# A change to a kernel

A Trainium2 kernel in Tile for eight cores. Each change is traced through the code before it is run; then its result is given, and at the end why.

## The inputs

From the reference program:

~~~python
kernel_name = 'mk_conv_seq_d2_conv_nchw512_r2_df1198'
~~~

The reference program's inputs, by name, type and shape, before any split over the cores:

~~~text
x: bfloat16 [4, 256, 32, 32]
L0_conv_wq: bfloat16 [256, 256]
L0_conv_wk: bfloat16 [256, 256]
L0_conv_wv: bfloat16 [256, 256]
L0_conv_dw_kernel: bfloat16 [768, 1, 5, 5]
L0_conv_pw_kernel: bfloat16 [768, 8, 1, 1]
L0_conv_proj_kernel: bfloat16 [256, 512, 1, 1]
L0_conv_bn_gamma: bfloat16 [256]
L0_conv_bn_beta: bfloat16 [256]
L0_conv_bn_mean: bfloat16 [256]
L0_conv_bn_var: bfloat16 [256]
L1_conv_f_w: bfloat16 [256, 256]
L1_conv_f_b: bfloat16 [256]
L1_conv_g_w: bfloat16 [256, 256]
L1_conv_g_b: bfloat16 [256]
L1_conv_h_w: bfloat16 [256, 256]
L1_conv_h_b: bfloat16 [256]
L1_conv_o_w: bfloat16 [256, 256]
L1_conv_o_b: bfloat16 [256]
~~~

## The kernel

This version passes the check below.

~~~python
import ml_dtypes
import numpy as np
from concourse import bass, mybir
from concourse.kernels.custom_comms.operand import DstId, remote_transfer
from concourse.libnrt import PhysicalAddress, get_dma_mask_from_physical, logical_to_physical_core_id
BF = mybir.dt.bfloat16
F32 = mybir.dt.float32
AF = mybir.ActivationFunctionType
ALU = mybir.AluOpType
AX = mybir.AxisListType
POOL = mybir.EngineType.Pool
G8 = [list(range(8))]
BN_EPS = 1e-5
NORM_EPS = 1e-5
ATT_EPS = 1e-15
NT = 8
NG = 4
def input_shard_spec():
    return {
        "x": (("core_a", "core_b"), None, None, None),
        "L0_conv_wk": ("hbm", None),
        "L0_conv_dw_kernel": ("hbm", None, None, None),
        "L0_conv_pw_kernel": ("hbm", None, None, None),
    }
def phys(arm, rank):
    lg = arm.logical - arm.logical % 8 + rank
    return logical_to_physical_core_id(lg, arm.node_id_4, trn_type="TRN2")
def route(arm, rank):
    ph = phys(arm, rank)
    return PhysicalAddress.from_phys(ph), get_dma_mask_from_physical(phys(arm, arm.logical % 8), ph)
def mask_to_zero(arm, rank):
    return get_dma_mask_from_physical(phys(arm, rank), phys(arm, 0))
def first_engines(mask, n):
    es = [e for e in range(16) if mask >> e & 1][:n]
    return sum(1 << e for e in es)
def const_table():
    p = np.arange(128)
    ident = np.eye(128)
    mask8 = (p[:, None] // 8 == p[None, :] // 8)
    fold = (p[:, None] % 32 == np.arange(32)[None, :])
    mask32 = ((p[:, None] % 32) // 8 == np.arange(32)[None, :] // 8)
    e = np.arange(33)
    maskb = (p[:, None, None] // 32 == np.arange(4)[None, :, None]) & ((e[None, None, :] == 32) | ((p[:, None, None] % 32) // 8 == e[None, None, :] // 8))
    rep = (p[:, None] % 32 == p[None, :] % 32)
    return np.concatenate([ident, mask8, fold, mask32, maskb.reshape(128, 132), rep], axis=1).astype(ml_dtypes.bfloat16)
def kernel(tc, ins, outs):
    nc = tc.nc
    pid = nc.partition_id()
    half = pid & 1
    with (
        tc.sbuf_pool(name="sb", bufs=1) as sb,
        tc.sbuf_pool(name="wk", bufs=2) as wkp,
        tc.psum_pool(name="pd", bufs=2) as pd,
        tc.psum_pool(name="pg", bufs=4) as pg,
        tc.manual_schedule(),
    ):
        body(tc, nc, pid, half, ins, outs[0], sb, wkp, pd, pg)
def body(tc, nc, pid, half, ins, out, sb, wkp, pd, pg):
    def T(shape, name, dt=BF):
        return sb.tile(shape, dt, name=name)
    def D2():
        return pd.tile([128, 2, 512], F32, name="d2", tag="d2")
    def B1(shape=(128, 512), dt=F32):
        return pg.tile(list(shape), dt, name="b1", tag="b1")
    mm = nc.tensor.matmul
    act = nc.scalar.activation
    V = nc.vector
    w5 = T([128, 5, 256], "w5")
    xs = T([128, 2, 1024], "xs")
    cst = T([128, 580], "cst")
    dw = T([128, 3, 25], "dw")
    pw = T([128, 3, 8], "pw")
    tab = nc.inline_tensor(const_table(), name="ctab")
    xv = ins["x"][0].rearrange("(t p) h w -> p t (h w)", p=128)
    dwv = ins["L0_conv_dw_kernel"].rearrange("(h t d) o a b -> t h d (o a b)", t=3, d=8)
    pwv = ins["L0_conv_pw_kernel"].rearrange("(h t d) i a b -> t h d (i a b)", t=3, d=8)
    nc.sync.dma_start(out=w5[:, 0:2, :], in_=ins["L0_conv_wq"].rearrange("(s p) c -> p s c", p=128))
    nc.scalar.dma_start(out=cst[:], in_=tab[:, :])
    nc.sync.dma_start(out=w5[:, 2, :], in_=ins["L0_conv_wk"][:, :])
    nc.scalar.dma_start(out=w5[:, 3:5, :], in_=ins["L0_conv_wv"].rearrange("(s p) c -> p s c", p=128))
    nc.gpsimd.dma_start(out=pw[:, 1, :], in_=pwv[1])
    nc.gpsimd.dma_start(out=dw[:, 1, :], in_=dwv[1])
    nc.sync.dma_start(out=xs[:, 0, :], in_=xv[:, 0, :])
    nc.scalar.dma_start(out=xs[:, 1, :], in_=xv[:, 1, :])
    for t in (2, 0):
        nc.sync.dma_start(out=pw[:, t, :], in_=pwv[t])
        nc.sync.dma_start(out=dw[:, t, :], in_=dwv[t])
    nc.scalar.preload_act_table_set("natural_log_exp_and_others")
    wn = {}
    for k in ("f", "g", "h", "o"):
        wn[k] = T([128, 2, 256], "w_" + k)
        nc.sync.dma_start(out=wn[k][:], in_=ins[f"L1_conv_{k}_w"].rearrange("(t p) c -> p t c", p=128))
    projn = T([128, 2, 512], "projn")
    nc.sync.dma_start(out=projn[:], in_=ins["L0_conv_proj_kernel"].rearrange("(t p) k a b -> p t (k a b)", p=128))
    vec = {}
    for k in ("L0_conv_bn_var", "L0_conv_bn_gamma", "L0_conv_bn_mean", "L0_conv_bn_beta", "L1_conv_f_b", "L1_conv_h_b", "L1_conv_o_b"):
        vec[k] = T([128, 2], "v_" + k)
        nc.sync.dma_start(out=vec[k][:], in_=ins[k].rearrange("(t p) -> p t", p=128))
    ident = cst[:, 0:128]
    mask8 = cst[:, 128:256]
    fold = cst[:, 256:288]
    mask32 = cst[:, 288:320]
    maskb = cst[:, 320:452].rearrange("p (c m) -> p c m", m=33)
    rep = cst[:, 452:580]
    eps_bn = T([128, 1], "eps_bn", F32)
    eps_at = T([128, 1], "eps_at", F32)
    warm = T([128, 512], "warm")
    V.memset(warm[:], 0.0)
    V.memset(eps_bn[:], BN_EPS)
    V.memset(eps_at[:], ATT_EPS)
    pads = [T([128, 36, 2, 18], f"pad{t}") for t in range(3)]
    W = [T([128, 6, 6, 2, 2, 32], f"W{t}") for t in range(3)]
    VT = T([128, NT, 129], "VT")
    VTc = T([128, 8, 4, 33], "VTc")
    PO = nc.gpsimd
    def clear(t):
        PO.memset(W[t][:, 5, :, 0, :, :], 0.0)
        PO.memset(W[t][:, 0, :, 1, :, :], 0.0)
        PO.memset(W[t][:, :, 5, :, 0, :], 0.0)
        PO.memset(W[t][:, :, 0, :, 1, :], 0.0)
        PO.memset(pads[t][:, 0:2, :, :], 0.0)
        PO.memset(pads[t][:, 34:36, :, :], 0.0)
        PO.memset(pads[t][:, :, :, 0:1], 0.0)
        PO.memset(pads[t][:, :, :, 17:18], 0.0)
    clear(1)
    clear(2)
    clear(0)
    PO.memset(VT[:, :, 128:129], 1.0)
    PO.memset(VTc[:, :, :, 32:33], 1.0)
    wps = B1()
    for _ in range(8):
        mm(wps[:], warm[:, 0:128], warm[:], start=True, stop=True)
    WT = T([128, 2, 3, 128], "WT")
    for ct in range(2):
        tp = B1((128, 1024), BF)
        for s in range(5):
            nc.tensor.transpose(tp[:, s * 128:(s + 1) * 128], w5[:, s, ct * 128:(ct + 1) * 128], ident)
        V.tensor_copy(
            WT[:, ct, :, :].rearrange("p t (h d) -> p t h d", d=8),
            tp[:, bass.ds(half * 256, 384)].rearrange("p (h t d) -> p t h d", t=3, d=8),
        )
    pwf = T([128, 3, 16, 8], "pwf")
    pwT = T([128, 3, 32], "pwT")
    def pointwise(t):
        V.tensor_tensor(
            pwf[:, t, :, :],
            pw[:, t, :].unsqueeze(1).to_broadcast([128, 16, 8]),
            mask8.rearrange("p (g c) -> p g c", c=8),
            ALU.mult,
        )
        pwp = B1()
        mm(pwp[:, 0:32], pwf[:, t, :, :].rearrange("p g c -> p (g c)"), fold, start=True, stop=True)
        V.tensor_copy(pwT[:, t, :], pwp[:, 0:32])
    def phase(t, py, px):
        return W[t][:, py:py + 5, px:px + 5, py, px, :]
    def taps(t, engs):
        V.tensor_tensor(
            phase(t, 0, 0),
            dw[:, t, :].rearrange("p (a b) -> p a b", b=5).unsqueeze(3).to_broadcast([128, 5, 5, 32]),
            pwT[:, t, :].unsqueeze(1).unsqueeze(1).to_broadcast([128, 5, 5, 32]),
            ALU.mult,
        )
        for i, e in enumerate(engs):
            dst = phase(t, (i + 1) // 2, (i + 1) % 2)
            if e == "a":
                act(dst, phase(t, 0, 0), AF.Copy)
            elif e == "v":
                V.tensor_copy(dst, phase(t, 0, 0))
            else:
                PO.tensor_copy(dst, phase(t, 0, 0))
    qr = T([128, 1024], "qr")
    def qkv(t):
        for h in range(2):
            ps = B1()
            for ct in range(2):
                mm(ps[:], WT[:, ct, t, :], xs[:, ct, h * 512:(h + 1) * 512], start=ct == 0, stop=ct == 1)
            act(pads[t][:, 2 + 16 * h:18 + 16 * h, :, 1:17], ps[:].rearrange("p (a x b) -> p a b x", x=16, b=2), AF.Copy)
            if t == 0:
                act(qr[:, h * 512:(h + 1) * 512], ps[:], AF.Relu)
    def conv(t, acc, lo, hi):
        for k in range(lo, hi):
            iy, ix = divmod(k, 6)
            for r in range(4):
                mm(
                    acc[r // 2][:, r % 2, 0:256],
                    W[t][32 * r:32 * r + 32, iy, ix, :, :, :].rearrange("p a b m -> p (a b m)"),
                    pads[t][32 * r:32 * r + 32, iy:iy + 31:2, ix % 2, ix // 2:ix // 2 + 16],
                    start=k == 0,
                    stop=k == 35,
                )
    pointwise(1)
    taps(1, "vva")
    qkv(1)
    pointwise(2)
    pointwise(0)
    qkv(2)
    taps(2, "pva")
    qkv(0)
    KT = T([128, NT, 128], "KT")
    for n2 in range(NT // 2):
        ps = B1()
        for i in range(2):
            nt = 2 * n2 + i
            for ct in range(2):
                mm(ps[:, i * 256:(i + 1) * 256], xs[:, ct, nt * 128:(nt + 1) * 128],
                   WT[:, ct, 1:3, :].rearrange("p t m -> p (t m)"), start=ct == 0, stop=ct == 1)
        psv = ps[:].rearrange("p (i m) -> p i m", i=2)
        V.tensor_scalar(KT[:, 2 * n2:2 * n2 + 2, :], psv[:, :, 0:128], 0.0, None, ALU.max)
        act(VT[:, 2 * n2:2 * n2 + 2, 0:128], psv[:, :, 128:256], AF.Copy)
    taps(0, "pva")
    kacc = [D2(), D2()]
    conv(1, kacc, 0, 36)
    kc = T([128, 4, 256], "kc")
    act(kc[:, 0:2, :], kacc[0][:, :, 0:256], AF.Relu)
    V.tensor_scalar(kc[:, 2:4, :], kacc[1][:, :, 0:256], 0.0, None, ALU.max)
    sps = B1()
    for nt in range(NT):
        mm(sps[:, 0:129], KT[:, nt, :], VT[:, nt, :], start=nt == 0, stop=nt == NT - 1)
    Sm = T([128, 128], "Sm")
    Sk = T([128, 128], "Sk")
    ksum = T([128, 1], "ksum", F32)
    V.tensor_copy(ksum[:], sps[:, 128:129])
    V.tensor_tensor(Sm[:], sps[:, 0:128], mask8, ALU.mult)
    V.tensor_scalar(Sk[:], mask8, ksum[:], None, ALU.mult)
    Aw = T([128, 2, 256], "Aw")
    aps = B1()
    for ct in range(2):
        for ot in range(2):
            mm(aps[:, ct * 256:(ct + 1) * 256], wn["f"][:, ot, ct * 128:(ct + 1) * 128], wn["g"][:, ot, :], start=ot == 0, stop=ot == 1)
    act(Aw[:].rearrange("p t m -> p (t m)"), aps[:], AF.Copy)
    vacc = [D2(), D2()]
    conv(2, vacc, 0, 36)
    vc = T([128, 4, 256], "vc")
    act(vc[:, 0:2, :], vacc[0][:, :, 0:256], AF.Copy)
    V.tensor_copy(vc[:, 2:4, :], vacc[1][:, :, 0:256])
    raw_mine = T([128, 1024], "raw_mine")
    lnd = T([128, 1024], "lnd", F32)
    rden = T([128, 1024], "rden")
    nps = []
    for h in range(2):
        sl = slice(h * 512, (h + 1) * 512)
        dps = B1()
        mm(dps[:], Sk[:], qr[:, sl], start=True, stop=True)
        act(lnd[:, sl], dps[:], AF.Ln, bias=eps_at[:])
        act(rden[:, sl], lnd[:, sl], AF.Exp, scale=-1.0)
        nps.append(B1())
        mm(nps[h][:], Sm[:], qr[:, sl], start=True, stop=True)
        V.tensor_tensor(raw_mine[:, sl], nps[h][:], rden[:, sl], ALU.mult)
    def tokens(src, evac):
        tp = B1((128, 1024), BF)
        for r in range(4):
            for j in range(2):
                i = 2 * r + j
                nc.tensor.transpose(tp[:, i * 128:(i + 1) * 128], src[:, r, j * 128:(j + 1) * 128], ident)
        evac(tp)
    KTc = T([128, 8, 128], "KTc")
    tokens(kc, lambda tp: V.tensor_copy(KTc[:].rearrange("p i m -> p (i m)"), tp[:]))
    qacc = [D2(), D2()]
    conv(0, qacc, 0, 12)
    tokens(vc, lambda tp: V.tensor_copy(VTc[:, :, :, 0:32], tp[:].rearrange("p (i c m) -> p i c m", i=8, c=4)))
    lnv = T([128, 2], "lnv", F32)
    inv = T([128, 2], "inv", F32)
    shift = T([128, 2], "shift", F32)
    act(lnv[:], vec["L0_conv_bn_var"][:], AF.Ln, bias=eps_bn[:])
    act(inv[:], lnv[:], AF.Exp, scale=-0.5)
    V.tensor_tensor(inv[:], inv[:], vec["L0_conv_bn_gamma"][:], ALU.mult)
    V.tensor_tensor(shift[:], inv[:], vec["L0_conv_bn_mean"][:], ALU.mult)
    V.tensor_tensor(shift[:], vec["L0_conv_bn_beta"][:], shift[:], ALU.subtract)
    projs = T([128, 2, 512], "projs")
    projT = T([128, 4, 256], "projT")
    for cot in range(2):
        V.tensor_scalar(projs[:, cot, :], projn[:, cot, :], inv[:, cot:cot + 1], None, ALU.mult)
    conv(0, qacc, 12, 20)
    scp = [B1(), B1()]
    for r in range(4):
        for j in range(2):
            mm(scp[r // 2][:, (r % 2) * 132:(r % 2) * 132 + 132], KTc[:, 2 * r + j, :],
               VTc[:, 2 * r + j, :, :].rearrange("p c m -> p (c m)"), start=j == 0, stop=j == 1)
    scm = T([128, 4, 4, 33], "scm")
    for k in range(2):
        V.tensor_tensor(scm[:, 2 * k:2 * k + 2, :, :], scp[k][:, 0:264].rearrange("p (r c m) -> p r c m", r=2, c=4),
                        maskb.unsqueeze(1).to_broadcast([128, 2, 4, 33]), ALU.mult)
    conv(0, qacc, 20, 28)
    ppt = B1((128, 1024), BF)
    for cot in range(2):
        for kt in range(4):
            nc.tensor.transpose(ppt[:, kt * 256 + cot * 128:kt * 256 + cot * 128 + 128], projs[:, cot, kt * 128:(kt + 1) * 128], ident)
    act(projT[:].rearrange("p k m -> p (k m)"), ppt[:], AF.Copy)
    scf = B1()
    for c in range(4):
        mm(scf[:, 0:132], rep, scm[:, :, c, :], start=c == 0, stop=c == 3)
    Smc = T([128, 4, 32], "Smc")
    Skc = T([128, 4, 32], "Skc")
    scv = scf[:, 0:132].rearrange("p (r m) -> p r m", r=4)
    V.tensor_tensor(Skc[:], scv[:, :, 32:33].to_broadcast([128, 4, 32]), mask32.unsqueeze(1).to_broadcast([128, 4, 32]), ALU.mult)
    V.tensor_copy(Smc[:], scv[:, :, 0:32])
    conv(0, qacc, 28, 36)
    qc = T([128, 4, 256], "qc")
    act(qc[:, 0:2, :], qacc[0][:, :, 0:256], AF.Relu)
    V.tensor_scalar(qc[:, 2:4, :], qacc[1][:, :, 0:256], 0.0, None, ALU.max)
    owT = T([128, 2, 256], "owT")
    otp = B1((128, 1024), BF)
    for cot in range(2):
        for kt in range(2):
            nc.tensor.transpose(otp[:, kt * 256 + cot * 128:kt * 256 + cot * 128 + 128], wn["o"][:, cot, kt * 128:(kt + 1) * 128], ident)
    act(owT[:].rearrange("p t m -> p (t m)"), otp[:, 0:512], AF.Copy)
    rawall = T([128, 2, 1024], "rawall")
    convall = [T([128, 2, 512], f"convall{h}") for h in range(2)]
    outb = [T([128, 8, 256], f"outb{g}") for g in range(4)]
    conv_mine = [T([128, 512], f"conv_mine{h}") for h in range(2)]
    with tc.collective(
        replica_groups=G8,
        shared_outs=[rawall[:]] + [c[:] for c in convall] + [o[:] for o in outb],
        sems=7,
    ) as cc:
        def pair_send(sem, src, dst):
            for arm in tc.SwitchCoreId([POOL], n=512):
                r = arm.logical % 8
                pa_s, ms = route(arm, r)
                pa_p, mp = route(arm, r ^ 1)
                es = first_engines(ms, 8)
                ep = first_engines(mp & ~es, 8)
                cc.remote_dma_fused([
                    remote_transfer(dst_ids=[DstId(pa_s.rid, pa_s.pnc)], dma_engine_mask=es, remote_sem=sem.sem, src=src, dst=dst[:, r % 2, :]),
                    remote_transfer(dst_ids=[DstId(pa_p.rid, pa_p.pnc)], dma_engine_mask=ep, remote_sem=sem.sem, src=src, dst=dst[:, r % 2, :]),
                ])
        pair_send(cc.sems[0], raw_mine[:], rawall)
        cc.wait_inc(cc.sems[0], 16, acquire=[rawall[:]])
        nd = [D2(), D2()]
        lnc = T([128, 2, 512], "lnc", F32)
        rdc = T([128, 2, 512], "rdc")
        for h in range(2):
            for S, o in ((Skc, 256), (Smc, 0)):
                for c in (2 * h, 2 * h + 1):
                    for r in range(4):
                        mm(nd[h][32 * r:32 * r + 32, c % 2, o:o + 256], S[32 * c:32 * c + 32, r, :], qc[32 * c:32 * c + 32, r, :], start=True, stop=True)
            act(lnc[:, h, :].rearrange("p (a b) -> p a b", a=2), nd[h][:, :, 256:512], AF.Ln, bias=eps_at[:])
            act(rdc[:, h, :], lnc[:, h, :], AF.Exp, scale=-1.0)
            V.tensor_tensor(conv_mine[h][:].rearrange("p (y x b) -> p b y x", x=16, b=2),
                            nd[h][:, :, 0:256].rearrange("p b (y x) -> p b y x", x=16),
                            rdc[:, h, :].rearrange("p (b y x) -> p b y x", b=2, x=16), ALU.mult)
            pair_send(cc.sems[1 + h], conv_mine[h][:], convall[h])
        for h in range(2):
            cc.wait_inc(cc.sems[1 + h], 16, acquire=[convall[h][:]])
        ohT = T([128, 2, 256], "ohT")
        ohp = B1()
        for ct in range(2):
            for kt in range(2):
                mm(ohp[:, ct * 256:(ct + 1) * 256], wn["h"][:, kt, ct * 128:(ct + 1) * 128], owT[:, kt, :], start=kt == 0, stop=kt == 1)
        act(ohT[:].rearrange("p t m -> p (t m)"), ohp[:], AF.Copy)
        svp = B1()
        for t in range(2):
            for kt in range(2):
                mm(svp[:, t:t + 1], wn["g"][:, kt, t * 128:(t + 1) * 128], vec["L1_conv_f_b"][:, kt:kt + 1], start=kt == 0, stop=kt == 1)
        for t in range(2):
            for kt in range(2):
                mm(svp[:, 2 + t:3 + t], owT[:, kt, t * 128:(t + 1) * 128], vec["L1_conv_h_b"][:, kt:kt + 1], start=kt == 0, stop=kt == 1)
        gfb = T([128, 2], "gfb", F32)
        obias = T([128, 2], "obias", F32)
        V.tensor_copy(gfb[:], svp[:, 0:2])
        V.tensor_tensor(obias[:], svp[:, 2:4], vec["L1_conv_o_b"][:], ALU.add)
        y = T([128, 2, 1024], "y")
        st = T([128, 2, 2, 6], "st", F32)
        mv = T([128, 2, 2], "mv", F32)
        rstd = T([128, 2], "rstd", F32)
        nmu = T([128, 2], "nmu")
        yp = [[B1(), B1()], [B1(), B1()]]
        def rows(ap, h):
            return ap.rearrange("p (y b x) -> p y b x", b=2, x=32)[:, :, h, :]
        for h in range(2):
            for cot in range(2):
                cs = slice(cot * 128, (cot + 1) * 128)
                mm(yp[h][cot][:], ident, rows(xs[:, cot, :], h), start=True, stop=False)
                for j in range(2):
                    mm(yp[h][cot][:], projT[:, j, cs], rows(rawall[:, j, :], h), start=False, stop=False)
        for h in range(2):
            for cot in range(2):
                cs = slice(cot * 128, (cot + 1) * 128)
                for j in range(2):
                    mm(yp[h][cot][:], projT[:, 2 + j, cs], convall[h][:, j, :], start=False, stop=j == 1)
                act(rows(y[:, cot, :], h), yp[h][cot][:].rearrange("p (y x) -> p y x", x=32), AF.Identity, bias=shift[:, cot:cot + 1])
                V.bn_stats(st[:, cot, h, :], yp[h][cot][:])
        for cot in range(2):
            V.bn_aggr(mv[:, cot, :], st[:, cot, :, :].rearrange("p a b -> p (a b)"))
        act(rstd[:], mv[:, :, 1], AF.Ln, bias=eps_bn[:])
        act(rstd[:], rstd[:], AF.Exp, scale=-0.5)
        V.tensor_tensor(mv[:, :, 0], mv[:, :, 0], shift[:], ALU.add)
        As = T([128, 2, 256], "As")
        for ct in range(2):
            V.tensor_scalar(As[:, ct, :], Aw[:, ct, :], rstd[:, ct:ct + 1], None, ALU.mult)
        V.tensor_tensor(nmu[:], mv[:, :, 0], rstd[:], ALU.mult)
        yob = T([128, 2, 512], "yob")
        for t in range(2):
            PO.tensor_scalar(yob[:, t, :], y[:, t, bass.ds(half * 512, 512)], obias[:, t:t + 1], None, ALU.add)
        ZT = T([128, NT, 256], "ZT")
        def values(n2):
            zp = B1()
            for i in range(2):
                nt = 2 * n2 + i
                for ct in range(2):
                    mm(zp[:, i * 256:(i + 1) * 256], y[:, ct, nt * 128:(nt + 1) * 128], ohT[:, ct, :], start=ct == 0, stop=ct == 1)
            act(ZT[:, 2 * n2:2 * n2 + 2, :].rearrange("p i m -> p (i m)"), zp[:], AF.Copy)
        values(0)
        values(1)
        bps = B1()
        U = T([128, 2, 512], "U")
        bb = T([128, 2], "bb", F32)
        ups = [B1(), B1()]
        for t in range(2):
            for ct in range(2):
                mm(ups[t][:], As[:, ct, t * 128:(t + 1) * 128], y[:, ct, bass.ds(half * 512, 512)], start=ct == 0, stop=ct == 1)
        for t in range(2):
            for ct in range(2):
                mm(bps[:, t:t + 1], Aw[:, ct, t * 128:(t + 1) * 128], nmu[:, ct:ct + 1], start=ct == 0, stop=ct == 1)
        V.tensor_tensor(bb[:], gfb[:], bps[:, 0:2], ALU.subtract)
        for t in range(2):
            V.tensor_scalar(U[:, t, :], ups[t][:], bb[:, t:t + 1], rstd[:, t:t + 1], ALU.add, ALU.mult)
        def energy(g):
            ep = D2()
            for h in range(2):
                for ct in range(2):
                    mm(ep[:, h, :], U[:, ct, g * 128:(g + 1) * 128], y[:, ct, h * 512:(h + 1) * 512], start=ct == 0, stop=ct == 1)
            nmx = wkp.tile([128, 1], F32, name="nmx")
            V.tensor_reduce(nmx[:], ep[:], AX.XY, ALU.max, negate=True)
            P = wkp.tile([128, 1024], BF, name="P")
            ss = wkp.tile([128, 1], F32, name="ss")
            act(P[:], ep[:].rearrange("p a b -> p (a b)"), AF.Exp, bias=nmx[:], accum_out=ss[:])
            return P, ss
        PT = [T([128, NT, 2, 128], f"PT{q}") for q in range(2)]
        def weights(g, P, ss):
            V.reciprocal(ss[:], ss[:])
            V.tensor_scalar(P[:], P[:], ss[:], None, ALU.mult)
            ptp = B1((128, 1024), BF)
            for nt in range(NT):
                nc.tensor.transpose(ptp[:, nt * 128:(nt + 1) * 128], P[:, nt * 128:(nt + 1) * 128], ident)
            V.tensor_copy(PT[g // 2][:, :, g % 2, :], ptp[:].rearrange("p (n m) -> p n m", n=NT))
        def result(q):
            for t in range(2):
                fp = B1()
                for nt in range(NT):
                    mm(fp[:, 0:256], ZT[:, nt, t * 128:(t + 1) * 128], PT[q][:, nt, :, :].rearrange("p g m -> p (g m)"), start=nt == 0, stop=nt == NT - 1)
                res = T([128, 256], f"res{q}{t}")
                V.tensor_tensor(res[:], fp[:, 0:256], yob[:, t, q * 256:(q + 1) * 256], ALU.add)
                i = 2 * q + t
                for arm in tc.SwitchCoreId([POOL], n=512):
                    r = arm.logical % 8
                    pa, m = route(arm, 0)
                    cc.remote_dma_fused([remote_transfer(dst_ids=[DstId(pa.rid, pa.pnc)], dma_engine_mask=m, remote_sem=cc.sems[3 + i].sem,
                                                         src=res[:], dst=outb[i][:, r, :])])
                    if r == 0:
                        cc.wait_inc(cc.sems[3 + i], sum(bin(mask_to_zero(arm, q)).count("1") for q in range(8)), acquire=[outb[i][:]])
        e0 = energy(0)
        e1 = energy(1)
        values(2)
        values(3)
        weights(0, *e0)
        e2 = energy(2)
        weights(1, *e1)
        result(0)
        e3 = energy(3)
        weights(2, *e2)
        weights(3, *e3)
        result(1)
    ov = out.rearrange("b (t p) h w -> p b t (h w)", p=128)
    with tc.If(pid == 0):
        for q in range(2):
            for t in range(2):
                for jj in range(2):
                    eng = nc.sync if jj == 0 else nc.scalar
                    eng.dma_start(
                        out=ov[:, :, t, jj * 512 + q * 256:jj * 512 + q * 256 + 256],
                        in_=outb[2 * q + t][:].rearrange("p (b j) m -> p b j m", j=2)[:, :, jj, :],
                    )
~~~

## The check

Each version is built for the chip and then run in the instruction-level simulator with its race detector on. The run must end, and the outputs must be finite and agree with the reference within bounds. A version can fail by a data race, a semaphore race, a deadlock, NaN or inf, wrong values, a read of memory that it has not written, or a refusal by the build. The simulator fills memory that was never written with NaN and refuses most reads of bytes that still belong to an earlier tile. Tile gives a tile its slot at its first write; tiles of one tag take their slots in the order in which the code first writes them, while other ready work may be reordered; a deadlock over slots is found when the kernel is built.

## Change 1, to the kernel above

~~~diff
--- before.py
+++ after.py
@@ -75,17 +75,18 @@
     dwv = ins["L0_conv_dw_kernel"].rearrange("(h t d) o a b -> t h d (o a b)", t=3, d=8)
     pwv = ins["L0_conv_pw_kernel"].rearrange("(h t d) i a b -> t h d (i a b)", t=3, d=8)
     nc.sync.dma_start(out=w5[:, 0:2, :], in_=ins["L0_conv_wq"].rearrange("(s p) c -> p s c", p=128))
-    nc.scalar.dma_start(out=cst[:], in_=tab[:, :])
+    nc.scalar.dma_start(out=cst[:, 0:288], in_=tab[:, 0:288])
+    nc.gpsimd.dma_start(out=pw[:, 1, :], in_=pwv[1])
+    nc.gpsimd.dma_start(out=dw[:, 1, :], in_=dwv[1])
     nc.sync.dma_start(out=w5[:, 2, :], in_=ins["L0_conv_wk"][:, :])
     nc.scalar.dma_start(out=w5[:, 3:5, :], in_=ins["L0_conv_wv"].rearrange("(s p) c -> p s c", p=128))
-    nc.gpsimd.dma_start(out=pw[:, 1, :], in_=pwv[1])
-    nc.gpsimd.dma_start(out=dw[:, 1, :], in_=dwv[1])
-    nc.sync.dma_start(out=xs[:, 0, :], in_=xv[:, 0, :])
-    nc.scalar.dma_start(out=xs[:, 1, :], in_=xv[:, 1, :])
+    nc.sync.dma_start(out=xs[:, :, 0:512], in_=xv[:, :, 0:512])
+    nc.scalar.dma_start(out=xs[:, :, 512:1024], in_=xv[:, :, 512:1024])
     for t in (2, 0):
         nc.sync.dma_start(out=pw[:, t, :], in_=pwv[t])
         nc.sync.dma_start(out=dw[:, t, :], in_=dwv[t])
     nc.scalar.preload_act_table_set("natural_log_exp_and_others")
+    nc.sync.dma_start(out=cst[:, 288:580], in_=tab[:, 288:580])
     wn = {}
     for k in ("f", "g", "h", "o"):
         wn[k] = T([128, 2, 256], "w_" + k)
@@ -113,32 +114,20 @@
     VT = T([128, NT, 129], "VT")
     VTc = T([128, 8, 4, 33], "VTc")
     PO = nc.gpsimd
-    def clear(t):
-        PO.memset(W[t][:, 5, :, 0, :, :], 0.0)
-        PO.memset(W[t][:, 0, :, 1, :, :], 0.0)
-        PO.memset(W[t][:, :, 5, :, 0, :], 0.0)
-        PO.memset(W[t][:, :, 0, :, 1, :], 0.0)
-        PO.memset(pads[t][:, 0:2, :, :], 0.0)
-        PO.memset(pads[t][:, 34:36, :, :], 0.0)
-        PO.memset(pads[t][:, :, :, 0:1], 0.0)
-        PO.memset(pads[t][:, :, :, 17:18], 0.0)
-    clear(1)
-    clear(2)
-    clear(0)
-    PO.memset(VT[:, :, 128:129], 1.0)
-    PO.memset(VTc[:, :, :, 32:33], 1.0)
+    def clear(t, e):
+        e.memset(W[t][:, 5, :, 0, :, :], 0.0)
+        e.memset(W[t][:, 0, :, 1, :, :], 0.0)
+        e.memset(W[t][:, :, 5, :, 0, :], 0.0)
+        e.memset(W[t][:, :, 0, :, 1, :], 0.0)
+        e.memset(pads[t][:, 0:2, :, :], 0.0)
+        e.memset(pads[t][:, 34:36, :, :], 0.0)
+        e.memset(pads[t][:, :, :, 0:1], 0.0)
+        e.memset(pads[t][:, :, :, 17:18], 0.0)
+    clear(1, V)
+    clear(2, PO)
     wps = B1()
     for _ in range(8):
         mm(wps[:], warm[:, 0:128], warm[:], start=True, stop=True)
-    WT = T([128, 2, 3, 128], "WT")
-    for ct in range(2):
-        tp = B1((128, 1024), BF)
-        for s in range(5):
-            nc.tensor.transpose(tp[:, s * 128:(s + 1) * 128], w5[:, s, ct * 128:(ct + 1) * 128], ident)
-        V.tensor_copy(
-            WT[:, ct, :, :].rearrange("p t (h d) -> p t h d", d=8),
-            tp[:, bass.ds(half * 256, 384)].rearrange("p (h t d) -> p t h d", t=3, d=8),
-        )
     pwf = T([128, 3, 16, 8], "pwf")
     pwT = T([128, 3, 32], "pwT")
     def pointwise(t):
@@ -169,12 +158,17 @@
             else:
                 PO.tensor_copy(dst, phase(t, 0, 0))
     qr = T([128, 1024], "qr")
-    def qkv(t):
+    def qkv(t, engs):
         for h in range(2):
             ps = B1()
             for ct in range(2):
                 mm(ps[:], WT[:, ct, t, :], xs[:, ct, h * 512:(h + 1) * 512], start=ct == 0, stop=ct == 1)
-            act(pads[t][:, 2 + 16 * h:18 + 16 * h, :, 1:17], ps[:].rearrange("p (a x b) -> p a b x", x=16, b=2), AF.Copy)
+            dst = pads[t][:, 2 + 16 * h:18 + 16 * h, :, 1:17]
+            src = ps[:].rearrange("p (a x b) -> p a b x", x=16, b=2)
+            if engs[h] == "a":
+                act(dst, src, AF.Copy)
+            else:
+                V.tensor_copy(dst, src)
             if t == 0:
                 act(qr[:, h * 512:(h + 1) * 512], ps[:], AF.Relu)
     def conv(t, acc, lo, hi):
@@ -189,30 +183,47 @@
                     stop=k == 35,
                 )
     pointwise(1)
-    taps(1, "vva")
-    qkv(1)
+    taps(1, "vvp")
+    clear(0, PO)
+    PO.memset(VT[:, :, 128:129], 1.0)
+    PO.memset(VTc[:, :, :, 32:33], 1.0)
+    WT = T([128, 2, 3, 128], "WT")
+    for ct in range(2):
+        tp = B1((128, 1024), BF)
+        for s in range(5):
+            nc.tensor.transpose(tp[:, s * 128:(s + 1) * 128], w5[:, s, ct * 128:(ct + 1) * 128], ident)
+        act(
+            WT[:, ct, :, :].rearrange("p t (h d) -> p t h d", d=8),
+            tp[:, bass.ds(half * 256, 384)].rearrange("p (h t d) -> p t h d", t=3, d=8),
+            AF.Copy,
+        )
+    for _ in range(3):
+        mm(wps[:], warm[:, 0:128], warm[:], start=True, stop=True)
+    qkv(1, "av")
+    qkv(2, "aa")
+    qkv(0, "aa")
+    kacc = [D2(), D2()]
+    conv(1, kacc, 0, 6)
     pointwise(2)
     pointwise(0)
-    qkv(2)
     taps(2, "pva")
-    qkv(0)
-    KT = T([128, NT, 128], "KT")
-    for n2 in range(NT // 2):
-        ps = B1()
-        for i in range(2):
-            nt = 2 * n2 + i
-            for ct in range(2):
-                mm(ps[:, i * 256:(i + 1) * 256], xs[:, ct, nt * 128:(nt + 1) * 128],
-                   WT[:, ct, 1:3, :].rearrange("p t m -> p (t m)"), start=ct == 0, stop=ct == 1)
-        psv = ps[:].rearrange("p (i m) -> p i m", i=2)
-        V.tensor_scalar(KT[:, 2 * n2:2 * n2 + 2, :], psv[:, :, 0:128], 0.0, None, ALU.max)
-        act(VT[:, 2 * n2:2 * n2 + 2, 0:128], psv[:, :, 128:256], AF.Copy)
-    taps(0, "pva")
-    kacc = [D2(), D2()]
-    conv(1, kacc, 0, 36)
+    conv(1, kacc, 6, 36)
     kc = T([128, 4, 256], "kc")
     act(kc[:, 0:2, :], kacc[0][:, :, 0:256], AF.Relu)
     V.tensor_scalar(kc[:, 2:4, :], kacc[1][:, :, 0:256], 0.0, None, ALU.max)
+    KT = T([128, NT, 128], "KT")
+    for n4 in range(2):
+        kp, vp = B1(), B1()
+        for ps, t in ((kp, 1), (vp, 2)):
+            for i in range(4):
+                nt = 4 * n4 + i
+                for ct in range(2):
+                    mm(ps[:, i * 128:(i + 1) * 128], xs[:, ct, nt * 128:(nt + 1) * 128], WT[:, ct, t, :], start=ct == 0, stop=ct == 1)
+        V.tensor_scalar(KT[:, 4 * n4:4 * n4 + 4, :], kp[:].rearrange("p (i m) -> p i m", i=4), 0.0, None, ALU.max)
+        act(VT[:, 4 * n4:4 * n4 + 4, 0:128], vp[:].rearrange("p (i m) -> p i m", i=4), AF.Copy)
+    taps(0, "pva")
+    vacc = [D2(), D2()]
+    conv(2, vacc, 0, 12)
     sps = B1()
     for nt in range(NT):
         mm(sps[:, 0:129], KT[:, nt, :], VT[:, nt, :], start=nt == 0, stop=nt == NT - 1)
@@ -222,14 +233,7 @@
     V.tensor_copy(ksum[:], sps[:, 128:129])
     V.tensor_tensor(Sm[:], sps[:, 0:128], mask8, ALU.mult)
     V.tensor_scalar(Sk[:], mask8, ksum[:], None, ALU.mult)
-    Aw = T([128, 2, 256], "Aw")
-    aps = B1()
-    for ct in range(2):
-        for ot in range(2):
-            mm(aps[:, ct * 256:(ct + 1) * 256], wn["f"][:, ot, ct * 128:(ct + 1) * 128], wn["g"][:, ot, :], start=ot == 0, stop=ot == 1)
-    act(Aw[:].rearrange("p t m -> p (t m)"), aps[:], AF.Copy)
-    vacc = [D2(), D2()]
-    conv(2, vacc, 0, 36)
+    conv(2, vacc, 12, 36)
     vc = T([128, 4, 256], "vc")
     act(vc[:, 0:2, :], vacc[0][:, :, 0:256], AF.Copy)
     V.tensor_copy(vc[:, 2:4, :], vacc[1][:, :, 0:256])
@@ -298,12 +302,18 @@
     qc = T([128, 4, 256], "qc")
     act(qc[:, 0:2, :], qacc[0][:, :, 0:256], AF.Relu)
     V.tensor_scalar(qc[:, 2:4, :], qacc[1][:, :, 0:256], 0.0, None, ALU.max)
+    Aw = T([128, 2, 256], "Aw")
+    aps = B1()
+    for ct in range(2):
+        for ot in range(2):
+            mm(aps[:, ct * 256:(ct + 1) * 256], wn["f"][:, ot, ct * 128:(ct + 1) * 128], wn["g"][:, ot, :], start=ot == 0, stop=ot == 1)
+    V.tensor_copy(Aw[:].rearrange("p t m -> p (t m)"), aps[:])
     owT = T([128, 2, 256], "owT")
     otp = B1((128, 1024), BF)
     for cot in range(2):
         for kt in range(2):
             nc.tensor.transpose(otp[:, kt * 256 + cot * 128:kt * 256 + cot * 128 + 128], wn["o"][:, cot, kt * 128:(kt + 1) * 128], ident)
-    act(owT[:].rearrange("p t m -> p (t m)"), otp[:, 0:512], AF.Copy)
+    V.tensor_copy(owT[:].rearrange("p t m -> p (t m)"), otp[:, 0:512])
     rawall = T([128, 2, 1024], "rawall")
     convall = [T([128, 2, 512], f"convall{h}") for h in range(2)]
     outb = [T([128, 8, 256], f"outb{g}") for g in range(4)]
@@ -334,20 +344,20 @@
                 for c in (2 * h, 2 * h + 1):
                     for r in range(4):
                         mm(nd[h][32 * r:32 * r + 32, c % 2, o:o + 256], S[32 * c:32 * c + 32, r, :], qc[32 * c:32 * c + 32, r, :], start=True, stop=True)
+        def finish(h):
             act(lnc[:, h, :].rearrange("p (a b) -> p a b", a=2), nd[h][:, :, 256:512], AF.Ln, bias=eps_at[:])
             act(rdc[:, h, :], lnc[:, h, :], AF.Exp, scale=-1.0)
             V.tensor_tensor(conv_mine[h][:].rearrange("p (y x b) -> p b y x", x=16, b=2),
                             nd[h][:, :, 0:256].rearrange("p b (y x) -> p b y x", x=16),
                             rdc[:, h, :].rearrange("p (b y x) -> p b y x", b=2, x=16), ALU.mult)
             pair_send(cc.sems[1 + h], conv_mine[h][:], convall[h])
-        for h in range(2):
-            cc.wait_inc(cc.sems[1 + h], 16, acquire=[convall[h][:]])
         ohT = T([128, 2, 256], "ohT")
         ohp = B1()
         for ct in range(2):
             for kt in range(2):
                 mm(ohp[:, ct * 256:(ct + 1) * 256], wn["h"][:, kt, ct * 128:(ct + 1) * 128], owT[:, kt, :], start=kt == 0, stop=kt == 1)
-        act(ohT[:].rearrange("p t m -> p (t m)"), ohp[:], AF.Copy)
+        finish(0)
+        V.tensor_copy(ohT[:].rearrange("p t m -> p (t m)"), ohp[:])
         svp = B1()
         for t in range(2):
             for kt in range(2):
@@ -359,6 +369,9 @@
         obias = T([128, 2], "obias", F32)
         V.tensor_copy(gfb[:], svp[:, 0:2])
         V.tensor_tensor(obias[:], svp[:, 2:4], vec["L1_conv_o_b"][:], ALU.add)
+        finish(1)
+        for h in range(2):
+            cc.wait_inc(cc.sems[1 + h], 16, acquire=[convall[h][:]])
         y = T([128, 2, 1024], "y")
         st = T([128, 2, 2, 6], "st", F32)
         mv = T([128, 2, 2], "mv", F32)
@@ -385,10 +398,10 @@
         act(rstd[:], mv[:, :, 1], AF.Ln, bias=eps_bn[:])
         act(rstd[:], rstd[:], AF.Exp, scale=-0.5)
         V.tensor_tensor(mv[:, :, 0], mv[:, :, 0], shift[:], ALU.add)
+        V.tensor_tensor(nmu[:], mv[:, :, 0], rstd[:], ALU.mult)
         As = T([128, 2, 256], "As")
         for ct in range(2):
             V.tensor_scalar(As[:, ct, :], Aw[:, ct, :], rstd[:, ct:ct + 1], None, ALU.mult)
-        V.tensor_tensor(nmu[:], mv[:, :, 0], rstd[:], ALU.mult)
         yob = T([128, 2, 512], "yob")
         for t in range(2):
             PO.tensor_scalar(yob[:, t, :], y[:, t, bass.ds(half * 512, 512)], obias[:, t:t + 1], None, ALU.add)
@@ -400,67 +413,84 @@
                 for ct in range(2):
                     mm(zp[:, i * 256:(i + 1) * 256], y[:, ct, nt * 128:(nt + 1) * 128], ohT[:, ct, :], start=ct == 0, stop=ct == 1)
             act(ZT[:, 2 * n2:2 * n2 + 2, :].rearrange("p i m -> p (i m)"), zp[:], AF.Copy)
-        values(0)
-        values(1)
+        for n2 in range(4):
+            values(n2)
         bps = B1()
         U = T([128, 2, 512], "U")
         bb = T([128, 2], "bb", F32)
+        bbr = T([128, 2], "bbr", F32)
+        for t in range(2):
+            for ct in range(2):
+                mm(bps[:, t:t + 1], Aw[:, ct, t * 128:(t + 1) * 128], nmu[:, ct:ct + 1], start=ct == 0, stop=ct == 1)
+        V.tensor_tensor(bb[:], gfb[:], bps[:, 0:2], ALU.subtract)
+        V.tensor_tensor(bbr[:], bb[:], rstd[:], ALU.mult)
         ups = [B1(), B1()]
         for t in range(2):
             for ct in range(2):
                 mm(ups[t][:], As[:, ct, t * 128:(t + 1) * 128], y[:, ct, bass.ds(half * 512, 512)], start=ct == 0, stop=ct == 1)
-        for t in range(2):
-            for ct in range(2):
-                mm(bps[:, t:t + 1], Aw[:, ct, t * 128:(t + 1) * 128], nmu[:, ct:ct + 1], start=ct == 0, stop=ct == 1)
-        V.tensor_tensor(bb[:], gfb[:], bps[:, 0:2], ALU.subtract)
-        for t in range(2):
-            V.tensor_scalar(U[:, t, :], ups[t][:], bb[:, t:t + 1], rstd[:, t:t + 1], ALU.add, ALU.mult)
+        for k in range(2):
+            ks = slice(k * 256, (k + 1) * 256)
+            act(U[:, 0, ks], ups[0][:, ks], AF.Identity, bias=bbr[:, 0:1], scale=rstd[:, 0:1])
+            V.tensor_scalar(U[:, 1, ks], ups[1][:, ks], bb[:, 1:2], rstd[:, 1:2], ALU.add, ALU.mult)
         def energy(g):
             ep = D2()
             for h in range(2):
                 for ct in range(2):
                     mm(ep[:, h, :], U[:, ct, g * 128:(g + 1) * 128], y[:, ct, h * 512:(h + 1) * 512], start=ct == 0, stop=ct == 1)
+            mx = wkp.tile([128, 2], F32, name="mx")
             nmx = wkp.tile([128, 1], F32, name="nmx")
-            V.tensor_reduce(nmx[:], ep[:], AX.XY, ALU.max, negate=True)
+            for h in range(2):
+                V.tensor_reduce(mx[:, h:h + 1], ep[:, h, :], AX.X, ALU.max)
+            V.tensor_reduce(nmx[:], mx[:], AX.X, ALU.max, negate=True)
             P = wkp.tile([128, 1024], BF, name="P")
             ss = wkp.tile([128, 1], F32, name="ss")
             act(P[:], ep[:].rearrange("p a b -> p (a b)"), AF.Exp, bias=nmx[:], accum_out=ss[:])
             return P, ss
-        PT = [T([128, NT, 2, 128], f"PT{q}") for q in range(2)]
-        def weights(g, P, ss):
+        def weights(P, ss):
             V.reciprocal(ss[:], ss[:])
-            V.tensor_scalar(P[:], P[:], ss[:], None, ALU.mult)
+            diag = wkp.tile([128, 128], BF, name="diag")
+            V.tensor_scalar(diag[:], ident, ss[:], None, ALU.mult)
             ptp = B1((128, 1024), BF)
+            PT = wkp.tile([128, 1024], BF, name="PT")
             for nt in range(NT):
-                nc.tensor.transpose(ptp[:, nt * 128:(nt + 1) * 128], P[:, nt * 128:(nt + 1) * 128], ident)
-            V.tensor_copy(PT[g // 2][:, :, g % 2, :], ptp[:].rearrange("p (n m) -> p n m", n=NT))
-        def result(q):
+                mm(ptp[:, nt * 128:(nt + 1) * 128], P[:, nt * 128:(nt + 1) * 128], diag[:], start=True, stop=True)
+            V.tensor_copy(PT[:, 0:512], ptp[:, 0:512])
+            act(PT[:, 512:1024], ptp[:, 512:1024], AF.Copy)
+            return PT
+        fps = {}
+        def result(g, PT):
+            q = g // 2
+            if g % 2 == 0:
+                fps[q] = [B1(), B1()]
             for t in range(2):
-                fp = B1()
+                fp = fps[q][t]
                 for nt in range(NT):
-                    mm(fp[:, 0:256], ZT[:, nt, t * 128:(t + 1) * 128], PT[q][:, nt, :, :].rearrange("p g m -> p (g m)"), start=nt == 0, stop=nt == NT - 1)
-                res = T([128, 256], f"res{q}{t}")
-                V.tensor_tensor(res[:], fp[:, 0:256], yob[:, t, q * 256:(q + 1) * 256], ALU.add)
-                i = 2 * q + t
-                for arm in tc.SwitchCoreId([POOL], n=512):
-                    r = arm.logical % 8
-                    pa, m = route(arm, 0)
-                    cc.remote_dma_fused([remote_transfer(dst_ids=[DstId(pa.rid, pa.pnc)], dma_engine_mask=m, remote_sem=cc.sems[3 + i].sem,
-                                                         src=res[:], dst=outb[i][:, r, :])])
-                    if r == 0:
-                        cc.wait_inc(cc.sems[3 + i], sum(bin(mask_to_zero(arm, q)).count("1") for q in range(8)), acquire=[outb[i][:]])
+                    mm(fp[:, (g % 2) * 128:(g % 2) * 128 + 128], ZT[:, nt, t * 128:(t + 1) * 128], PT[:, nt * 128:(nt + 1) * 128], start=nt == 0, stop=nt == NT - 1)
+                if g % 2:
+                    send(q, t, fp)
+        def send(q, t, fp):
+            i = 2 * q + t
+            res = T([128, 256], f"res{i}")
+            V.tensor_tensor(res[:], fp[:, 0:256], yob[:, t, q * 256:(q + 1) * 256], ALU.add)
+            for arm in tc.SwitchCoreId([POOL], n=512):
+                r = arm.logical % 8
+                pa, m = route(arm, 0)
+                cc.remote_dma_fused([remote_transfer(dst_ids=[DstId(pa.rid, pa.pnc)], dma_engine_mask=m, remote_sem=cc.sems[3 + i].sem,
+                                                     src=res[:], dst=outb[i][:, r, :])])
+                if r == 0:
+                    cc.wait_inc(cc.sems[3 + i], sum(bin(mask_to_zero(arm, k)).count("1") for k in range(8)), acquire=[outb[i][:]])
         e0 = energy(0)
         e1 = energy(1)
-        values(2)
-        values(3)
-        weights(0, *e0)
+        p0 = weights(*e0)
         e2 = energy(2)
-        weights(1, *e1)
-        result(0)
+        p1 = weights(*e1)
         e3 = energy(3)
-        weights(2, *e2)
-        weights(3, *e3)
-        result(1)
+        result(0, p0)
+        result(1, p1)
+        p2 = weights(*e2)
+        result(2, p2)
+        p3 = weights(*e3)
+        result(3, p3)
     ov = out.rearrange("b (t p) h w -> p b t (h w)", p=128)
     with tc.If(pid == 0):
         for q in range(2):
~~~

### Trace

1. The hunks in order.
 - Loads: `cst` is split into columns 0:288 (scalar) and 288:580 (sync), `xs` is split by columns instead of by channel tile, and the `pw`/`dw` loads on gpsimd move earlier.
 - `clear(t, e)` takes an engine: V for 1, Pool for 2, and Pool for 0 later with the VT/VTc memsets. The `WT` block moves after `taps(1)` and is evacuated by ACT.
 - `qkv` takes engine letters.
 - `wps` gets three later matmuls, all `qkv` calls come early, `conv(1)` is split 6/30, KT/VT use two B1 tiles per four tokens, and `conv(2)` is split 12/24.
 - `Aw` moves after `qc`, and `Aw`, `owT` and `ohT` are evacuated on V.
 - `finish(h)` is separated from the `nd` matmuls, and the waits on `sems[1+h]` follow `finish(1)`.
 - `nmu` moves up, all `values` run early, `bbr` is added, and U is split between ACT and V.
 - `energy` reduces in two halves (`mx`).
 - `weights` uses `diag` matmuls into `ptp` and a `wkp` tile `PT`. `result`/`send` accumulate per g in `fps`.

2. Split loads. `cst[:, 0:288]` covers ident (0:128), mask8 (128:256) and fold (256:288), which are the early users. mask32, maskb and rep lie in 288:580, loaded by `nc.sync.dma_start(out=cst[:, 288:580], ...)` before any of their readers in the text. The two `xs` DMAs cover columns 0:512 and 512:1024 for both channel tiles, so the union is whole. Tile derives the waits from the accessed ranges. Closed.

3. Is padding or weight data read unwritten? `clear(1, V)` precedes `taps(1)` and `qkv(1)`. `clear(2, PO)` is also early. `clear(0, PO)` stands before `qkv(0)`, `taps(0)` and `conv(0)`. Interior columns 1:17 of rows 2:34 come from `qkv`, with h=0 writing 2:18 and h=1 writing 18:34. The frame is 0:2, 34:36, column 0 and column 17. W phases fill `py:py+5`, `px:px+5`, and the remaining index (5 for parity 0, 0 for parity 1) is memset. `VT[:, :, 128:129]` and VTc column 32 are memset before `sps` and `scp`. All bytes have a writer.

4. Early PSUM slots: does the late use of `wps` deadlock tag b1 with bufs=4? First writes run `wps` (1), `pwp` of pointwise(1) (2), `tp` ct=0 (3), `tp` ct=1 (4). Then the three extra matmuls finish `wps`. The first `qkv(1)` tile needs a fifth allocation: `pwp` has been consumed by the copy into `pwT`, and `wps` is done before it in PE order. No cycle. Pool d2 has two slots of two banks and b1 four banks, eight in total.

5. Does `act(WT..., tp[:, bass.ds(half * 256, 384)]...)` reach outside? half=0 gives 0:384 and half=1 gives 256:640, while five transposes write 0:640. ScalarE may read bf16 PSUM at an element-aligned start. It closes on bounds.

6. Convolutions and KT. `kacc` takes both d2 slots at `conv(1, kacc, 0, 6)`. No other D2 is written until `vacc`, after `kc` reads `kacc`. Start is k==0 and stop is k==35, so the split leaves the group open in its own banks: r uses acc r//2, bank r%2. For KT, n4=0 covers nt 0..3, n4=1 covers nt 4..7. In `kp` each 128-column group finishes its ct=0,1 pair before the next `start=True`, so clearing the bank's bits harms no open sum. `vacc` follows `kc`; `taps(2)` precedes `conv(2)`; `taps(0)` precedes `conv(0)`. Values are unchanged.

7. `Aw` is written by `V.tensor_copy` before `As` and `bps` read it. `owT` and `ohT` likewise precede their readers. `finish(0)` and `finish(1)` read `nd` after both matmul loops. Each send uses its own `sems[1+h]`, and both `cc.wait_inc` calls with 16 follow both sends. Does each core still send before it waits? Yes: `finish(1)` calls `pair_send` ahead of the wait loop. No circular wait.

8. U. The old form is (ups+bb)*rstd. The ACT form is `scale=rstd`, `bias=bbr` with bbr = bb*rstd, equal algebraically. `bb` comes from `bps`, now before `ups`. `nmu` is written after `mv` is shifted, before `bps`. Columns ks 0:256 and 256:512 cover all of U for t=0 (ACT) and t=1 (V), in different `ups` tiles. Closed.

9. `energy`: `mx[:, h:h+1]` is written for h=0,1, then the negated maximum of both is taken. It is the same value as the XY reduction. Slots of P and ss: e0 and e1 fill two, `weights(*e0)` comes before energy(2), and `weights(*e1)` before energy(3). Closed.

10. `weights` arithmetic: `mm(ptp block, P block, diag)` computes P_block.T @ diag, so element [m,q] is P[q,m]*ss[q]. That is the transposed, normalised weight. Correct in value.

11. Is the output of that instruction legal? `ptp = B1((128, 1024), BF)` declares a bfloat16 PSUM tile. The old writer was `nc.tensor.transpose(ptp[...], P[...], ident)`. The new one is `mm(ptp[:, nt * 128:(nt + 1) * 128], P[...], diag[:], start=True, stop=True)`, and `mm = nc.tensor.matmul`, an ordinary matmul with no transpose argument. The Trainium skill's PSUM page states that on TRN2 TensorE writes fp32 out, except transposes, which write the input dtype uncast; bf16 output of a non-transpose matmul is listed for the later chip only. `diag` is scaled, not the identity, and the call is not the transpose mode. The operand thus breaks a trn2 hardware rule at nt=0 of the first `weights(*e0)`. A 1024-column fp32 tile would be 4 KiB, over one bank, so bf16 is what makes the tile fit its single bank. Every other `mm` destination (`wps`, `ps`, `kp`, `vp`, `sps`, `aps`, `ohp`, `svp`, `zp`, `bps`, `ups`, `fp`) uses the F32 default; all other BF tiles (`tp`, `ppt`, `otp`) are written by transposes. The finding stands.

12. Remaining places. `V.tensor_copy(PT[:, 0:512], ptp[:, 0:512])` and the ACT copy of 512:1024 read one bank from two engines; Tile serialises same-bank pairs within a tensor, so no collision. `PT` has two slots: p0 and p1 are read by result(0) and result(1) before p2 is written. `fps[1]` holds two b1 slots while weights(e3) takes one, three of four. In `fp`, g even fills 0:128 to its stop before g odd starts 128:256, so cleared bits do no harm. `send` has a distinct `res{i}` and `sems[3+i]` for i=0..3.

13. Weighing: data flow, slots and semaphores close everywhere. The one fault is the bf16 destination of a plain matmul, independent of schedule and met when the kernel is built. The printed lines do not show the builder's own check, so some chance remains that it lets the operand through, in which case the values would be right. The forecast is a refusal by the build.

Verdict before the run: the build refuses it (chance of passing: 21 in 100).

### Result

The version was refused by the build.

~~~text
AssertionError: matmul output must be fp32 out.dtype=bfloat16
~~~

## Trying a fix

Step 11 found it: out.dtype=bfloat16 is `ptp`, declared `B1((128, 1024), BF)` and written by a plain `mm`. This repair keeps the `diag` product but gives it fp32 destinations; 1024 fp32 columns need two banks, here two `B1()` tiles, one per evacuating engine.

~~~diff
--- before.py
+++ after.py
@@ -451,10 +451,10 @@
             diag = wkp.tile([128, 128], BF, name="diag")
             V.tensor_scalar(diag[:], ident, ss[:], None, ALU.mult)
-            ptp = B1((128, 1024), BF)
+            ptp = [B1(), B1()]
             PT = wkp.tile([128, 1024], BF, name="PT")
             for nt in range(NT):
-                mm(ptp[:, nt * 128:(nt + 1) * 128], P[:, nt * 128:(nt + 1) * 128], diag[:], start=True, stop=True)
-            V.tensor_copy(PT[:, 0:512], ptp[:, 0:512])
-            act(PT[:, 512:1024], ptp[:, 512:1024], AF.Copy)
+                mm(ptp[nt // 4][:, (nt % 4) * 128:(nt % 4) * 128 + 128], P[:, nt * 128:(nt + 1) * 128], diag[:], start=True, stop=True)
+            V.tensor_copy(PT[:, 0:512], ptp[0][:])
+            act(PT[:, 512:1024], ptp[1][:], AF.Copy)
             return PT
         fps = {}
~~~

Each product now lands in fp32, four 128-column blocks per bank, and the copies cast to bf16. The new risk is slots of b1: at `weights(*e3)` the two tiles of `fps[1]` stay open beside two of `ptp`, exactly four, and those of `weights(*e2)` are already evacuated. `fps[0]` is sent before `weights(*e2)`. Rounding `diag` to bf16 is small. A fault further on that the refusal hid remains possible. Chance of passing: 86 in 100.

The patched version passed the check.

The pass confirms that fp32 destinations satisfy the build and that two `ptp` tiles fit b1 beside `fps[1]`. It does not prove the dtype of `diag` exact enough beyond the check's bounds, and the patched version was not run on a chip. The patch cures the fault for the check. It keeps the `diag` product and the split evacuation; it gives up one free b1 slot, so `weights(*e3)` now uses all four.

## Why change 1 failed

The rule comes from the message, and the Trainium skill's PSUM page says the same: on trn2 TensorE writes fp32, except transposes, which write the input dtype uncast. The arithmetic was sound; the output dtype was what the build refused.

The first kernel used the same bfloat16 `ptp` shape, but `nc.tensor.transpose` wrote it; that protected the tile.

On a chip. The build refuses this version, so no program exists and nothing reaches a chip.

The trace in hindsight. Step 11 decided it; step 13 left open whether the builder checks the dtype, and the result settles that. Step 11's list of `mm` destinations ("Every other") omits `pwp`, `dps`, `nps`, `scp`, `scf`, `yp` and the D2 tiles; they too are F32, so its claim holds. Step 1's "four tokens" should read four blocks of 128 tokens, and the step leaves out that the third copy in `taps(1)` moved from ACT to Pool.

To carry over. When a change turns a PE transpose into an ordinary matmul, check the dtype of the PSUM tile it writes: on trn2 a bfloat16 destination is allowed to a transpose of bfloat16 data but not to a plain matmul, and widening it to fp32 doubles its bytes, so each matmul's output must still fit one 2 KiB bank and the tiles must still fit their pool.
